# A change to a kernel

A Trainium2 kernel in raw Bass. Each change is traced through the code before it is run; then its result is given, and at the end why.

## The inputs

From the reference program:

~~~python
kernel_name = 'mk_prb_d1_jaxref_r8_9fe5c6'
~~~

The reference program's inputs, by name, type and shape:

~~~text
L0_attn_x: float32 [32, 256, 128]
L0_attn_Wq: float32 [128, 128]
L0_attn_bq: float32 [128]
L0_attn_Wk: float32 [128, 128]
L0_attn_bk: float32 [128]
L0_attn_Wv: float32 [128, 128]
L0_attn_bv: float32 [128]
L0_attn_Wo: float32 [128, 128]
L0_attn_bo: float32 [128]
L0_attn_Wt: float32 [128, 1]
L0_attn_bt: float32 [1]
L0_attn_Wg: float32 [128, 128]
L0_attn_bg: float32 [128]
L0_ffn_weight: float32 [128, 128]
~~~

## The kernel

This version passes the check below.

~~~python
from contextlib import ExitStack
import concourse.bass as bass
from concourse import mybir
P = 128
F32 = mybir.dt.float32
BF16 = mybir.dt.bfloat16
ALU = mybir.AluOpType
ACT = mybir.ActivationFunctionType
AX = mybir.AxisListType
B, S, D = 32, 256, 128
H, DH = 16, 8
KEEP = S // 4
T = S // P
PARTS = 3
STACK = PARTS * PARTS * DH
EPS_LN = 1e-5
NORM_FLOOR = 1e-12
Q_SCALE = 0.25
REMOVED = -4.0
IS_REMOVED = -2.0
N_DMA_STACK = 2 * PARTS * PARTS
def build(nc, x, Wq, bq, Wk, bk, Wv, bv, Wo, bo, Wt, bt, Wg, bg, Wf, out):
    ctx = ExitStack()
    with ctx:
        def sb(name, shape, dt=F32):
            return ctx.enter_context(nc.sbuf_tensor(name, shape, dt))
        def psum(name):
            return ctx.enter_context(nc.psum_tensor(name, [P, 512], F32))
        def sem(name):
            return ctx.enter_context(nc.semaphore(name))
        ident = sb("ident", [P, P])
        w_all = sb("w_all", [P, 4 * D])
        w_ffn_raw = sb("w_ffn_raw", [P, D])
        w_ffn_sign = sb("w_ffn_sign", [P, D])
        w_ffn = sb("w_ffn", [P, D])
        w_o = sb("w_o", [P, D])
        wt_col = sb("wt_col", [P, 1])
        wt_wide = sb("wt_wide", [P, P])
        bias_all = sb("bias_all", [P, 4 * D])
        bias_o = sb("bias_o", [P, T, D])
        bias_t = sb("bias_t", [P, 1])
        ones_col = sb("ones_col", [P, 1])
        neg_half = sb("neg_half", [P, 4 * H])
        x_in = sb("x_in", [P, T, D])
        bn = sb("bn", [P, T, 6])
        mv = sb("mv", [P, T, 2])
        var_eps = sb("var_eps", [P, T])
        rstd0 = sb("rstd0", [P, T])
        rstd_t = sb("rstd_t", [P, T])
        rstd = sb("rstd", [P, T])
        xn = sb("xn", [P, T, D])
        xnT = sb("xnT", [P, S])
        xsum = sb("xsum", [P, 1])
        qkvg = sb("qkvg", [P, T, 4 * D])
        v_ext = sb("v_ext", [P, T, H, DH + 1])
        sq = sb("sq", [P, T, 2 * D])
        norm2 = sb("norm2", [P, T * 2 * H])
        inv0 = sb("inv0", [P, T * 2 * H])
        inv_t = sb("inv_t", [P, T * 2 * H])
        inv = sb("inv", [P, T * 2 * H])
        qkn = sb("qkn", [P, T, 2 * D])
        rest = sb("rest", [P, 2 * S])
        parts = sb("parts", [P, PARTS, 2 * S], BF16)
        q_stack = sb("q_stack", [STACK, H * S], BF16)
        k_stack = sb("k_stack", [STACK, H * S], BF16)
        gate_e = sb("gate_e", [P, T, D])
        gate = sb("gate", [P, T, D])
        temp_w = sb("temp_w", [P, 6])
        exp_scale = sb("exp_scale", [P, 1])
        work = sb("work", [P, T, S])
        top8 = sb("top8", [P, T, 8])
        expd = sb("expd", [P, T, S])
        probs = sb("probs", [P, T, S])
        probsT = sb("probsT", [P, T, S])
        copied_mark = sb("copied_mark", [P, 1])
        rden = sb("rden", [P, T])
        attn = sb("attn", [P, T, D])
        attnT = sb("attnT", [P, S])
        mix = sb("mix", [P, T, D])
        base = sb("base", [P, T, D])
        res = sb("res", [P, T, D])
        p_tr = psum("p_tr")
        p_proj = [psum(f"p_proj{t}") for t in range(T)]
        p_score = [psum(f"p_score{t}") for t in range(T)]
        p_prT = [psum(f"p_prT{t}") for t in range(T)]
        p_small = psum("p_small")
        s_const = sem("s_const")
        s_ident0 = sem("s_ident0")
        s_ident = sem("s_ident")
        s_setup = sem("s_setup")
        s_wfT = sem("s_wfT")
        s_wsign = sem("s_wsign")
        s_x = sem("s_x")
        s_var = sem("s_var")
        s_rstd0 = sem("s_rstd0")
        s_xn = sem("s_xn")
        s_xT = sem("s_xT")
        s_xnT = sem("s_xnT")
        s_xsum = sem("s_xsum")
        s_proj = sem("s_proj")
        s_z = sem("s_z")
        s_qkvg = sem("s_qkvg")
        s_vext = sem("s_vext")
        s_sq = sem("s_sq")
        s_norm2 = sem("s_norm2")
        s_inv0 = sem("s_inv0")
        s_qkn = sem("s_qkn")
        s_qkT = sem("s_qkT")
        s_rest = sem("s_rest")
        s_parts = sem("s_parts")
        s_pchain = sem("s_pchain")
        s_stack = sem("s_stack")
        s_gexp = sem("s_gexp")
        s_tz = sem("s_tz")
        s_texp = sem("s_texp")
        s_escale = sem("s_escale")
        s_fchain = sem("s_fchain")
        s_score = sem("s_score")
        s_copied = sem("s_copied")
        s_exp = sem("s_exp")
        s_hchain = sem("s_hchain")
        s_probs = sem("s_probs")
        s_prT = sem("s_prT")
        s_prTc = sem("s_prTc")
        s_av = sem("s_av")
        s_attn = sem("s_attn")
        s_aT = sem("s_aT")
        s_aTc = sem("s_aTc")
        s_y = sem("s_y")
        s_bchain = sem("s_bchain")
        s_res = sem("s_res")
        s_out = sem("s_out")
        x_v = x.rearrange("b (t p) d -> b p t d", p=P)
        out_v = out.rearrange("b (t p) d -> b p t d", p=P)
        N_CONST = 14
        def chain(eng, semaphore):
            eng.sem_clear(semaphore)
            count = [0]
            def link(ins):
                count[0] += 1
                ins.then_inc(semaphore, 1)
                eng.wait_ge(semaphore, count[0])
            return link
        block = ctx.enter_context(nc.Block())
        @block.sync
        def _(sp):
            for i, w in enumerate((Wq, Wk, Wv, Wg)):
                sp.dma_start(w_all[:, i * D:(i + 1) * D], w).then_inc(s_const, 16)
            for i, v in enumerate((bq, bk, bv, bg)):
                sp.dma_start(bias_all[:, i * D:(i + 1) * D],
                             v.rearrange("(a d) -> a d", a=1).broadcast_to([P, D])).then_inc(s_const, 16)
            for t in range(T):
                sp.dma_start(bias_o[:, t, :], bo.rearrange("(a d) -> a d", a=1).broadcast_to([P, D])).then_inc(s_const, 16)
            sp.dma_start(bias_t[:, :], bt.rearrange("(a d) -> a d", a=1).broadcast_to([P, 1])).then_inc(s_const, 16)
            sp.dma_start(w_o[:, :], Wo).then_inc(s_const, 16)
            sp.dma_start(w_ffn_raw[:, :], Wf).then_inc(s_const, 16)
            sp.dma_start(wt_col[:, :], Wt).then_inc(s_const, 16)
            with sp.Fori(0, B) as b:
                sp.wait_ge(s_res, b)
                sp.dma_start(x_in[:, :, :], x_v[b]).then_inc(s_x, 16)
                sp.wait_ge(s_parts, b + 1)
                for i in range(PARTS):
                    for j in range(PARTS):
                        r0 = (i * PARTS + j) * DH
                        for dst, part, c0 in ((q_stack, i, 0), (k_stack, j, S)):
                            sp.dma_start(dst[r0:r0 + DH, :].rearrange("d (h s) -> d h s", h=H),
                                         parts[:, part, c0:c0 + S]).then_inc(s_stack, 16)
                sp.wait_ge(s_res, b + 1)
                sp.dma_start(out_v[b], res[:, :, :]).then_inc(s_out, 16)
            sp.wait_ge(s_out, 16 * B)
        @block.gpsimd
        def _(pool):
            pool.memset(ident[:, :], 0.0).then_inc(s_ident0, 1)
            pool.wait_ge(s_ident0, 1)
            pool.affine_select(out=ident[:, :], in_=ident[:, :], compare_op=ALU.not_equal, fill=1.0, base=0,
                               pattern=[[-1, P]], channel_multiplier=1).then_inc(s_ident, 1)
            pool.memset(neg_half[:, :], -0.5).then_inc(s_ident, 1)
            pool.memset(ones_col[:, :], 1.0).then_inc(s_ident, 1)
            pool.memset(v_ext[:, :, :, DH:DH + 1], 1.0).then_inc(s_ident, 1)
            pool.wait_ge(s_ident, 4)
            with pool.Fori(0, B) as n:
                link = chain(pool, s_pchain)
                pool.wait_ge(s_var, n + 1)
                pool.tensor_tensor(rstd0[:, :], var_eps[:, :], neg_half[:, 0:T], ALU.pow).then_inc(s_rstd0, 1)
                pool.wait_ge(s_qkvg, 2 * n + 2)
                pool.tensor_tensor(sq[:, :, :], qkvg[:, :, 0:2 * D], qkvg[:, :, 0:2 * D], ALU.mult).then_inc(s_sq, 1)
                pool.wait_ge(s_norm2, n + 1)
                pool.tensor_tensor(inv0[:, :], norm2[:, :], neg_half[:, :], ALU.pow).then_inc(s_inv0, 1)
                pool.wait_ge(s_rest, 2 * n + 2)
                pool.wait_ge(s_stack, 16 * N_DMA_STACK * n)
                for i in range(PARTS - 1):
                    link(pool.tensor_tensor(parts[:, i, :], rest[:, :], ones_col[:, 0:1].broadcast_to([P, 2 * S]), ALU.mult))
                    link(pool.tensor_tensor(rest[:, :], rest[:, :], parts[:, i, :], ALU.subtract))
                pool.tensor_copy(parts[:, PARTS - 1, :], rest[:, :]).then_inc(s_parts, 1)
        @block.tensor
        def _(pe):
            pe.wait_ge(s_const, 16 * N_CONST)
            pe.wait_ge(s_ident, 4)
            pe.transpose(p_tr[:, 0:P], w_ffn_raw[:, :], ident[:, :]).then_inc(s_wfT, 1)
            pe.wait_ge(s_setup, 2)
            with pe.Fori(0, B) as n:
                pe.wait_ge(s_xn, n + 1)
                for t in range(T):
                    mm = pe.transpose(p_tr[:, t * P:(t + 1) * P], xn[:, t, :], ident[:, :])
                mm.then_inc(s_xT, 1)
                pe.wait_ge(s_xnT, n + 1)
                for t in range(T):
                    pe.matmul(p_proj[t][:, :], xnT[:, t * P:(t + 1) * P], w_all[:, :], start=True, stop=True).then_inc(s_proj, 1)
                pe.wait_ge(s_xsum, n + 1)
                pe.matmul(p_small[:, 32:33], wt_wide[:, :], xsum[:, :], start=True, stop=True).then_inc(s_z, 1)
                pe.wait_ge(s_qkn, 2 * n + 2)
                for c in range(2):
                    for t in range(T):
                        mm = pe.transpose(p_tr[:, (c * T + t) * P:(c * T + t + 1) * P], qkn[:, t, c * D:(c + 1) * D], ident[:, :])
                mm.then_inc(s_qkT, 1)
                with pe.Fori(0, H) as h:
                    g = n * H + h
                    pe.wait_ge(s_stack, 16 * N_DMA_STACK * (n + 1))
                    for t in range(T):
                        pe.wait_ge(s_probs, 2 * g + t)
                        pe.wait_ge(s_exp, 2 * g + t)
                        pe.matmul(p_score[t][:, 0:S], q_stack[:, bass.ds(h * S + t * P, P)], k_stack[:, bass.ds(h * S, S)],
                                  start=True, stop=True).then_inc(s_score, 1)
                    for t in range(T):
                        pe.wait_ge(s_probs, 2 * g + t + 1)
                        for j in range(T):
                            mm = pe.transpose(p_prT[t][:, j * P:(j + 1) * P], probs[:, t, j * P:(j + 1) * P], ident[:, :])
                        mm.then_inc(s_prT, 1)
                    for t in range(T):
                        pe.wait_ge(s_prTc, 2 * g + t + 1)
                        pe.wait_ge(s_attn, 2 * g + t)
                        for j in range(T):
                            mm = pe.matmul(p_small[:, 16 * t:16 * t + DH + 1], probsT[:, t, j * P:(j + 1) * P],
                                           v_ext[:, j, bass.ds(h, 1), :], start=(j == 0), stop=(j == T - 1))
                        mm.then_inc(s_av, 1)
                pe.wait_ge(s_attn, 2 * H * (n + 1))
                for t in range(T):
                    mm = pe.transpose(p_tr[:, t * P:(t + 1) * P], attn[:, t, :], ident[:, :])
                mm.then_inc(s_aT, 1)
                for t in range(T):
                    pe.matmul(p_proj[1][:, t * P:(t + 1) * P], xnT[:, t * P:(t + 1) * P], w_ffn[:, :], start=True, stop=True)
                pe.wait_ge(s_aTc, n + 1)
                for t in range(T):
                    mm = pe.matmul(p_proj[0][:, t * P:(t + 1) * P], attnT[:, t * P:(t + 1) * P], w_o[:, :], start=True, stop=True)
                mm.then_inc(s_y, 1)
        @block.scalar
        def _(act):
            act.wait_ge(s_wfT, 1)
            act.activation(w_ffn_sign[:, :], p_tr[:, 0:P], ACT.Sign).then_inc(s_wsign, 1)
            with act.Fori(0, B) as n:
                act.wait_ge(s_xT, n + 1)
                act.copy(xnT[:, :], p_tr[:, 0:S]).then_inc(s_xnT, 1)
                act.wait_ge(s_qkvg, 2 * n + 2)
                act.activation(gate_e[:, :, :], qkvg[:, :, 3 * D:4 * D], ACT.Exp, scale=-1.0).then_inc(s_gexp, 1)
                act.copy(v_ext[:, :, :, 0:DH], qkvg[:, :, 2 * D:3 * D].rearrange("p t (h d) -> p t h d", h=H)).then_inc(s_vext, 1)
                act.wait_ge(s_tz, n + 1)
                act.activation(temp_w[:, 1:2], temp_w[:, 0:1], ACT.Exp, scale=-1.0).then_inc(s_texp, 1)
                act.wait_ge(s_qkT, n + 1)
                act.mul(rest[:, 0:S], p_tr[:, 0:S], Q_SCALE).then_inc(s_rest, 1)
                act.copy(rest[:, S:2 * S], p_tr[:, S:2 * S]).then_inc(s_rest, 1)
                act.wait_ge(s_escale, n + 1)
                with act.Fori(0, H) as h:
                    g = n * H + h
                    for t in range(T):
                        act.wait_ge(s_copied, 2 * g + t + 1)
                        act.wait_ge(s_probs, 2 * g + t)
                        act.activation(expd[:, t, :], p_score[t][:, 0:S], ACT.Exp, scale=exp_scale[:, 0:1]).then_inc(s_exp, 1)
                    for t in range(T):
                        act.wait_ge(s_prT, 2 * g + t + 1)
                        act.copy(probsT[:, t, :], p_prT[t][:, 0:S]).then_inc(s_prTc, 1)
                act.wait_ge(s_aT, n + 1)
                act.copy(attnT[:, :], p_tr[:, 0:S]).then_inc(s_aTc, 1)
        @block.vector
        def _(dve):
            dve.wait_ge(s_const, 16 * N_CONST)
            dve.wait_ge(s_wsign, 1)
            dve.wait_ge(s_ident, 4)
            dve.tensor_tensor(w_ffn[:, :], w_ffn_sign[:, :], ident[:, :], ALU.add).then_inc(s_setup, 1)
            dve.tensor_copy(wt_wide[:, :], wt_col[:, 0:1].broadcast_to([P, P])).then_inc(s_setup, 1)
            with dve.Fori(0, B) as n:
                link = chain(dve, s_fchain)
                dve.wait_ge(s_x, 16 * n + 16)
                for t in range(T):
                    link(dve.bn_stats(bn[:, t, :], x_in[:, t, :]))
                for t in range(T):
                    link(dve.bn_aggr(mv[:, t, :], bn[:, t, :]))
                dve.tensor_scalar(var_eps[:, :], mv[:, :, 1], EPS_LN, None, ALU.add).then_inc(s_var, 1)
                dve.wait_ge(s_rstd0, n + 1)
                dve.wait_ge(s_var, n + 1)
                link(dve.tensor_tensor(rstd_t[:, :], rstd0[:, :], rstd0[:, :], ALU.mult))
                link(dve.tensor_tensor(rstd_t[:, :], rstd_t[:, :], var_eps[:, :], ALU.mult))
                link(dve.tensor_scalar(rstd_t[:, :], rstd_t[:, :], -0.5, 1.5, ALU.mult, ALU.add))
                link(dve.tensor_tensor(rstd[:, :], rstd_t[:, :], rstd0[:, :], ALU.mult))
                for t in range(T):
                    ins = dve.tensor_scalar(xn[:, t, :], x_in[:, t, :], mv[:, t, 0:1], rstd[:, t:t + 1], ALU.subtract, ALU.mult)
                    if t == 0:
                        link(ins)
                ins.then_inc(s_xn, 1)
                dve.wait_ge(s_xnT, n + 1)
                dve.tensor_reduce(xsum[:, :], xnT[:, :], AX.X, ALU.add).then_inc(s_xsum, 1)
                for t in range(T):
                    dve.wait_ge(s_proj, 2 * n + t + 1)
                    dve.tensor_tensor(qkvg[:, t, :], p_proj[t][:, :], bias_all[:, :], ALU.add).then_inc(s_qkvg, 1)
                dve.wait_ge(s_z, n + 1)
                dve.tensor_scalar(temp_w[:, 0:1], p_small[:, 32:33], 1.0 / S, bias_t[:, 0:1], ALU.mult, ALU.add).then_inc(s_tz, 1)
                dve.wait_ge(s_sq, n + 1)
                link(dve.tensor_reduce(norm2[:, :], sq[:, :, :].rearrange("p t (c d) -> p (t c) d", d=DH), AX.X, ALU.add))
                dve.tensor_scalar(norm2[:, :], norm2[:, :], NORM_FLOOR ** 2, None, ALU.max).then_inc(s_norm2, 1)
                dve.wait_ge(s_texp, n + 1)
                link(dve.tensor_scalar(temp_w[:, 2:3], temp_w[:, 1:2], 1.0, None, ALU.add))
                link(dve.reciprocal(temp_w[:, 3:4], temp_w[:, 2:3]))
                link(dve.tensor_scalar(temp_w[:, 4:5], temp_w[:, 3:4], 0.5, Q_SCALE, ALU.add, ALU.mult))
                dve.reciprocal(exp_scale[:, :], temp_w[:, 4:5]).then_inc(s_escale, 1)
                dve.wait_ge(s_inv0, n + 1)
                dve.wait_ge(s_norm2, n + 1)
                link(dve.tensor_tensor(inv_t[:, :], inv0[:, :], inv0[:, :], ALU.mult))
                link(dve.tensor_tensor(inv_t[:, :], inv_t[:, :], norm2[:, :], ALU.mult))
                link(dve.tensor_scalar(inv_t[:, :], inv_t[:, :], -0.5, 1.5, ALU.mult, ALU.add))
                link(dve.tensor_tensor(inv[:, :], inv_t[:, :], inv0[:, :], ALU.mult))
                dve.wait_ge(s_qkvg, 2 * n + 2)
                for t in range(T):
                    dve.tensor_tensor(qkn[:, t, :].rearrange("p (c d h) -> p c h d", c=2, d=DH),
                                      qkvg[:, t, 0:2 * D].rearrange("p (c h d) -> p c h d", c=2, d=DH),
                                      inv[:, t * 2 * H:(t + 1) * 2 * H].rearrange("p (c h a) -> p c h a", c=2, a=1).broadcast_to([P, 2, H, DH]),
                                      ALU.mult).then_inc(s_qkn, 1)
                dve.wait_ge(s_gexp, n + 1)
                link(dve.tensor_scalar(gate_e[:, :, :], gate_e[:, :, :], 1.0, None, ALU.add))
                link(dve.reciprocal(gate[:, :, :], gate_e[:, :, :]))
                with dve.Fori(0, H) as h:
                    g = n * H + h
                    hlink = chain(dve, s_hchain)
                    for t in range(T):
                        dve.wait_ge(s_score, 2 * g + t + 1)
                        hlink(dve.tensor_copy(work[:, t, :], p_score[t][:, 0:S]))
                        dve.memset(copied_mark[:, :], 0.0).then_inc(s_copied, 1)
                        for r in range(KEEP // 8):
                            hlink(dve.max(top8[:, t, :], work[:, t, :]))
                            hlink(dve.match_replace(work[:, t, :], top8[:, t, :], work[:, t, :], REMOVED))
                        dve.wait_ge(s_exp, 2 * g + t + 1)
                        dve.wait_ge(s_prT, 2 * g + t)
                        dve.scalar_tensor_tensor(out=probs[:, t, :], in0=work[:, t, :], scalar=IS_REMOVED, in1=expd[:, t, :],
                                                 op0=ALU.is_lt, op1=ALU.mult).then_inc(s_probs, 1)
                    for t in range(T):
                        dve.wait_ge(s_av, 2 * g + t + 1)
                        o = p_small[:, 16 * t:16 * t + DH + 1]
                        hlink(dve.reciprocal(rden[:, t:t + 1], o[:, DH:DH + 1]))
                        dve.tensor_scalar(attn[:, t, bass.ds(h * DH, DH)], o[:, 0:DH], rden[:, t:t + 1], None,
                                          ALU.mult).then_inc(s_attn, 1)
                blink = chain(dve, s_bchain)
                dve.wait_ge(s_y, n + 1)
                link3 = p_proj[0][:, 0:S].rearrange("p (t d) -> p t d", t=T)
                blink(dve.tensor_tensor(mix[:, :, :], link3, xn[:, :, :], ALU.subtract))
                blink(dve.tensor_tensor(mix[:, :, :], mix[:, :, :], bias_o[:, :, :], ALU.add))
                blink(dve.tensor_tensor(mix[:, :, :], mix[:, :, :], gate[:, :, :], ALU.mult))
                blink(dve.tensor_tensor(base[:, :, :], p_proj[1][:, 0:S].rearrange("p (t d) -> p t d", t=T), x_in[:, :, :], ALU.add))
                dve.wait_ge(s_out, 16 * n)
                dve.tensor_tensor(res[:, :, :], base[:, :, :], mix[:, :, :], ALU.add).then_inc(s_res, 1)
_INS = ["L0_attn_x", "L0_attn_Wq", "L0_attn_bq", "L0_attn_Wk", "L0_attn_bk", "L0_attn_Wv", "L0_attn_bv", "L0_attn_Wo",
        "L0_attn_bo", "L0_attn_Wt", "L0_attn_bt", "L0_attn_Wg", "L0_attn_bg", "L0_ffn_weight"]
def kernel(**inputs):
    import numpy as _np
    import concourse.bacc as _bacc
    from concourse import mybir as _mybir
    from concourse.bass_utils import run_bass_kernel_spmd as _run
    nc = _bacc.Bacc("TRN2", target_bir_lowering=False, num_devices=1)
    arrays, args = {}, []
    for name in _INS:
        a = _np.ascontiguousarray(inputs[name])
        arrays[f"in_{name}"] = a
        args.append(nc.dram_tensor(f"in_{name}", a.shape, _mybir.dt.from_np(a.dtype), kind="ExternalInput").ap())
    args.append(nc.dram_tensor("out_0", (B, S, D), _mybir.dt.float32, kind="ExternalOutput").ap())
    build(nc, *args)
    r = _run(nc, [arrays], core_ids=[0])
    return r.results[0]["out_0"]
~~~

## The check

Each version is built for the chip and then run in the instruction-level simulator with its race detector on. The run must end, and the outputs must be finite and agree with the reference within bounds. A version can fail by a data race, a semaphore race, a deadlock, NaN or inf, wrong values, a read of memory that it has not written, or a refusal by the build. The simulator fills memory that was never written with NaN and refuses most reads of bytes that still belong to an earlier tile. The race detector takes semaphore waits and drains, with what follows from them, as order. Queue order serves between TensorE's matmuls and transposes, except in the row-tile case below; on another engine it does not order a compute instruction's write after an earlier compute instruction's read, whatever the distance. It also counts as data races, when nothing orders them, two engines on one PSUM bank and 32-partition quadrant, reads included; two matmuls from different row tiles of one tiling mode into one bank and quadrant; and two Pool instructions in which different Q7 cores both read or both write the same 16 partitions, the cores being counted from each operand's start partition. A wait on an engine's compute instruction covers its earlier compute instructions. Most reads of SBUF or PSUM bytes last written under another tensor's name are refused, padding included.

## Change 1, to the kernel above

~~~diff
--- before.py
+++ after.py
@@ -117,6 +117,7 @@
         s_fchain = sem("s_fchain")
         s_score = sem("s_score")
         s_copied = sem("s_copied")
+        s_round = [sem(f"s_round{t}") for t in range(T)]
         s_exp = sem("s_exp")
         s_hchain = sem("s_hchain")
         s_probs = sem("s_probs")
@@ -262,7 +263,7 @@
                 with act.Fori(0, H) as h:
                     g = n * H + h
                     for t in range(T):
-                        act.wait_ge(s_copied, 2 * g + t + 1)
+                        act.wait_ge(s_copied, g + 1)
                         act.wait_ge(s_probs, 2 * g + t)
                         act.activation(expd[:, t, :], p_score[t][:, 0:S], ACT.Exp, scale=exp_scale[:, 0:1]).then_inc(s_exp, 1)
                     for t in range(T):
@@ -330,12 +331,20 @@
                     g = n * H + h
                     hlink = chain(dve, s_hchain)
                     for t in range(T):
+                        dve.sem_clear(s_round[t])
+                    for t in range(T):
                         dve.wait_ge(s_score, 2 * g + t + 1)
-                        hlink(dve.tensor_copy(work[:, t, :], p_score[t][:, 0:S]))
-                        dve.memset(copied_mark[:, :], 0.0).then_inc(s_copied, 1)
-                        for r in range(KEEP // 8):
-                            hlink(dve.max(top8[:, t, :], work[:, t, :]))
-                            hlink(dve.match_replace(work[:, t, :], top8[:, t, :], work[:, t, :], REMOVED))
+                        dve.tensor_copy(work[:, t, :], p_score[t][:, 0:S]).then_inc(s_round[t], 1)
+                    dve.memset(copied_mark[:, :], 0.0).then_inc(s_copied, 1)
+                    for r in range(KEEP // 8):
+                        for t in range(T):
+                            dve.wait_ge(s_round[t], 2 * r + 1)
+                            dve.max(top8[:, t, :], work[:, t, :]).then_inc(s_round[t], 1)
+                        for t in range(T):
+                            dve.wait_ge(s_round[t], 2 * r + 2)
+                            dve.match_replace(work[:, t, :], top8[:, t, :], work[:, t, :], REMOVED).then_inc(s_round[t], 1)
+                    for t in range(T):
+                        dve.wait_ge(s_round[t], KEEP // 4 + 1)
                         dve.wait_ge(s_exp, 2 * g + t + 1)
                         dve.wait_ge(s_prT, 2 * g + t)
                         dve.scalar_tensor_tensor(out=probs[:, t, :], in0=work[:, t, :], scalar=IS_REMOVED, in1=expd[:, t, :],
~~~

### Trace

1. The diff, hunk by hunk.
 - Hunk 1 adds two semaphores, `s_round0` and `s_round1`, held in the list `s_round`.
 - Hunk 2, on the scalar engine: the wait before the exponent goes from `s_copied >= 2*g + t + 1` to `s_copied >= g + 1`. It gates reads of `p_score[t]` and writes of `expd[:, t, :]`.
 - Hunk 3, on the vector engine: it clears `s_round[t]` per head, copies both score tiles into `work` first, does one `memset` of `copied_mark` with one increment of `s_copied`, and then interleaves `max` and `match_replace` for t = 0 and t = 1. The `probs` loop becomes a separate loop after the rounds.
 - The tensor engine's block is untouched.

2. Hunk 1: space. No tensor is added. Two semaphores join roughly fifty, and the Trainium skill gives 256 per NeuronCore. This fits.

3. The counts of `s_round[t]`. KEEP = 256 // 4 = 64, so there are KEEP // 8 = 8 rounds.
 - The copy takes the semaphore from 0 to 1.
 - Round 0: `max` waits for 1 and raises it to 2; `match_replace` waits for 2 and raises it to 3.
 - Round 3: `max` waits for 7 and makes 8; `match_replace` waits for 8 and makes 9.
 - Round 7: `max` waits for 15 and makes 16; `match_replace` waits for 16 and makes 17.
 - The final wait is `KEEP // 4 + 1` = 16 + 1 = 17, which matches the last value.

4. Read-after-write inside the rounds. `max` of t reads `work[:, t, :]` after a wait on the write before it, and `match_replace` reads `top8[:, t, :]` after a wait on that `max`. The next `max` overwrites `top8` after `s_round[t] >= 2r + 1`, which counts the `match_replace` that read it. The two values of t use disjoint slices, so each chain is ordered by its own semaphore.

5. Hunk 2: does `s_copied >= g + 1` cover both copies? The copies no longer have a `hlink` wait before `dve.memset(copied_mark[:, :], 0.0).then_inc(s_copied, 1)`. The check states that a wait on an engine's compute instruction covers its earlier compute instructions, so a wait on that memset covers both copies. There is one increment per head: 1 after head 0, and g + 1 after head g. On the count alone, the wait is consistent, and vector and scalar reads of `p_score[t]` stay apart.

6. Now the order in which the score tiles are produced. The tensor engine's loop, unchanged, reads:
 `pe.wait_ge(s_probs, 2 * g + t)`
 `pe.wait_ge(s_exp, 2 * g + t)`
 `pe.matmul(p_score[t][:, 0:S], ...).then_inc(s_score, 1)`
 For g = 0, t = 0 both waits ask for 0 and pass, so `s_score` becomes 1. For g = 0, t = 1 they ask for `s_probs >= 1` and `s_exp >= 1`.

7. Who supplies `s_probs` = 1? Only `dve.scalar_tensor_tensor(... probs[:, t, :] ...).then_inc(s_probs, 1)`, whose first execution is head 0, t = 0. There is no priming increment elsewhere. So the second score matmul of head 0 waits until the first probabilities of the same head exist.

8. Who supplies `s_exp` = 1? The scalar engine's exponent for head 0, t = 0, which first waits for `s_copied >= 1`.

9. The old order under those waits: the vector engine waited for `s_score >= 1`, copied tile 0, marked it, ran eight rounds and wrote `probs[:, 0, :]`. That made `s_probs` = 1 before it ever asked for `s_score >= 2`. The exponent of t = 0 needed only `s_copied >= 1`, available after the first copy. The dependence ran forward.

10. The new order, by hand, at n = 0, h = 0, g = 0.
 - Vector: it clears `s_round[0]` and `s_round[1]`. At t = 0 it waits for `s_score >= 1`, met by the first matmul, and issues the copy. At t = 1 it executes `dve.wait_ge(s_score, 2 * g + t + 1)`, which is `s_score >= 2`.
 - Tensor: it waits for `s_probs >= 1` before the matmul that would make `s_score` = 2.
 - Scalar: it waits for `s_copied >= 1`. The only increment is on the memset, which stands after the t = 1 copy in the vector stream.
 Can the vector engine pass its wait and reach the `probs` loop first? The wait sits in its own instruction stream ahead of the memset, every round and the `scalar_tensor_tensor`, so it cannot.

11. Is there another increment of `s_score` that could lift it to 2? Its only `then_inc` is on the score matmul. The earlier heads cannot help, because this is the first one. For a later head the arithmetic is the same: s_score = 2g + 1 against a wait for 2g + 2, and s_probs = 2g against a wait for 2g + 1. The cycle would recur at every g, but it is met at g = 0.

12. Other engines during that stop. Sync sits at `sp.wait_ge(s_res, b + 1)` with b = 0, since `s_res` comes after the head loop. Pool finished its part of batch 0 and waits at `s_var >= 2` for the next batch. Neither increments `s_score`, `s_probs`, `s_exp` or `s_copied`.

13. Could a race be reported before the stop? Before it, the changed code executes only two clears and one copy.
 - The clears find semaphores that nothing has yet incremented or waited on.
 - The copy of tile 0 reads `p_score[0]` after `s_score >= 1`, which the producing matmul carries, and it is the first write of `work[:, 0, :]`.
 - The scalar engine is blocked and does not touch `p_score[0]`, and the tensor engine is blocked before writing `p_score[1]`.
 Nothing unordered is reached.

14. Remaining places, which execution would not reach. The clear of `s_round[t]` at the next head follows the vector engine's own wait for 17, the semaphore's last value. The `probs` write keeps its waits on `s_exp` and on `s_prT >= 2g + t`. New operands keep the shapes and memories of the old ones, so no build rule is newly in play.

15. Weighing. The counts of the new semaphores and the merged `s_copied` are sound by themselves. The certain fault is the circular wait of steps 6 to 10: vector needs the second score, and tensor needs the first probabilities, which vector issues only after that score. It holds on every schedule at the first head of the first batch. The forecast is a deadlock.

Verdict before the run: it deadlocks (chance of passing: 2 in 100).

### Result

The version deadlocked.

~~~text
DeadlockException: Deadlock detected!
simulate(): machine quiescent with 18 timeline(s) still parked — deadlock:
  core 0 I-123: parked on SemWait { wait: SyncWait { sync_type: semaphore, id: 107, ant_name: Some("s_var"), wait_mode: sem_ge_reg, wait_value: None, wait_reg: Some("Pool_tmp_120") }, receive_overhead_ns: 35 }
  core 0 I-205: parked on SemWait { wait: SyncWait { sync_type: semaphore, id: 137, ant_name: Some("s_probs"), wait_mode: sem_ge_reg, wait_value: None, wait_reg: Some("PE_tmp_202") }, receive_overhead_ns: 12 }
  core 0 I-294: parked on SemWait { wait: SyncWait { sync_type: semaphore, id: 132, ant_name: Some("s_copied"), wait_mode: sem_ge_reg, wait_value: None, wait_reg: Some("Activation_tmp_290") }, receive_overhead_ns: 4 }
  core 0 I-419: parked on SemWait { wait: SyncWait { sync_type: semaphore, id: 131, ant_name: Some("s_score"), wait_mode: sem_ge_reg, wait_value: None, wait_reg: Some("DVE_tmp_416") }, receive_overhead_ns: 7 }
[cut]
~~~

## Trying a fix

Steps 6 to 10 found this: I-205 is the `s_probs` wait (`PE_tmp_202`), I-419 the `s_score` wait (`DVE_tmp_416`), I-294 the `s_copied` wait. The repair tried here lets both score matmuls of a head wait only on the previous head's readers, `2 * g`.

~~~diff
--- before.py
+++ after.py
@@ -219,6 +219,6 @@
                     pe.wait_ge(s_stack, 16 * N_DMA_STACK * (n + 1))
                     for t in range(T):
-                        pe.wait_ge(s_probs, 2 * g + t)
-                        pe.wait_ge(s_exp, 2 * g + t)
+                        pe.wait_ge(s_probs, 2 * g)
+                        pe.wait_ge(s_exp, 2 * g)
                         pe.matmul(p_score[t][:, 0:S], q_stack[:, bass.ds(h * S + t * P, P)], k_stack[:, bass.ds(h * S, S)],
                                   start=True, stop=True).then_inc(s_score, 1)
~~~

At head g, 2g counts both exponents and both `probs` writes of earlier heads, so each `p_score[t]` is free and `work` is read out before `s_score` admits the new copies. At g = 0 both matmuls pass. The exponent of t = 1 still waits for `s_probs >= 2g + 1`, which needs only the t = 0 exponent. The new risk is a semaphore race on `s_score`, whose two increments now follow in TensorE order, as `s_proj` already does. A pass is expected. Chance of passing: 93 in 100.

The patched version passed the check.

The pass confirms that waiting for `2 * g` ends the deadlock and reports no race; it was not run on a chip. The patch cures the fault and adds no order, since for t = 0 both waits keep their old value and for t = 1 each asks for one less. "needs only the t = 0 exponent" is false: the first `probs` write also waits for `s_round[0] >= 17` and `s_prT >= 2g`. The scalar engine's unchanged `act.wait_ge(s_probs, 2 * g + t)` still holds the second exponent behind that write.

## Why change 1 failed

The deciding rule is that a wait blocks the rest of its engine's stream, as the parked waits in the message show. In the passing kernel the same tensor waits were safe, because tile 0 reached `probs` before the vector engine asked for the second score. A chip would hang too, since the cycle lies in the semaphore values; this is not run.

The trace in hindsight. Step 10 decided it, with steps 6 and 7 supplying the tensor engine's waits and the single source of `s_probs`, and step 12 placing Pool at its wait for the next batch; these hold. The patched version's pass in the simulator bears out steps 3 to 5: the `s_round` counts up to 17 and the single `s_copied` increment per head ran clean there.

To carry over. When a consumer is changed to take both tiles before finishing the first, check the producer's wait for the second tile: if it counts a result that the consumer now issues only after both tiles, the two streams block each other.
